# A change to a kernel

A Trainium2 kernel in raw Bass. Each change is traced through the code before it is run; then its result is given, and at the end why.

## The inputs

The reference program's inputs, by name, type and shape:

~~~text
x: float32 [8, 256, 128]
ctx_512: float32 [8, 64, 64]
L0_xattn_Wq: float32 [128, 128]
L0_xattn_bq: float32 [128]
L0_xattn_Wk: float32 [64, 128]
L0_xattn_bk: float32 [128]
L0_xattn_Wv: float32 [64, 128]
L0_xattn_bv: float32 [128]
L0_xattn_Wo: float32 [128, 128]
L0_xattn_bo: float32 [128]
L0_ffn_Wg: float32 [8, 128, 512]
L0_ffn_Wu: float32 [8, 128, 512]
L0_ffn_Wd: float32 [8, 512, 128]
~~~

## The kernel

This version passes the check below. Parts that the changes do not touch are left out, as marked.

~~~python
from contextlib import ExitStack
import concourse.bass as bass
from concourse import mybir
from concourse.alu_op_type import AluOpType as ALU
F32 = mybir.dt.float32
BF16 = mybir.dt.bfloat16
F16 = mybir.dt.float16
I32 = mybir.dt.int32
F32R = mybir.dt.float32r
ACT = mybir.ActivationFunctionType
AX = mybir.AxisListType
P = 128
EPS = 1e-5
X_SCALE = 256.0
W_TOP = 2.0 ** 13
def build(nc, x, ctx_in, Wq, bq, Wk, bk, Wv, bv, Wo, bo, Wg, Wu, Wd, out):
    B, LQ, D = x.shape
    _, LK, DC = ctx_in.shape
    E, _, F = Wg.shape
    H = 16
    DH = D // H
    SCALE = float(DH) ** -0.5
    T = LQ // P
    NT = B * T
    R = 4
    J = H // R
    PAIRS = H // 2
    VC = 2 * DH + 2
    CB = 512 // LQ
    NC = B // CB
    CH = CB * LQ
    FT = F // P
    WE = FT * P
    KT_TILES = B * LK // P
    assert D == P and 2 * LK == P and FT == 4 and CH == 512 and NT == 16
    with ExitStack() as es:
        def sb(name, shape, dt=F32):
            return es.enter_context(nc.sbuf_tensor(name, shape, dt))
        def sem(name):
            return es.enter_context(nc.semaphore(name))
        x_sb = sb("x_sb", [P, NT, D])
        ctx_sb = sb("ctx_sb", [P, KT_TILES, DC])
        wq_sb = sb("wq_sb", [P, D])
        wk_sb = sb("wk_sb", [DC + 1, D])
        wv_sb = sb("wv_sb", [DC + 1, D])
        wo_sb = sb("wo_sb", [P, D])
        bq_sb = sb("bq_sb", [P, 1])
        bo_sb = sb("bo_sb", [P, D])
        w32 = sb("w32", [P, 3, E, WE])
        w16 = sb("w16", [P, 6, E, WE], F16)
        w_op = sb("w_op", [P, R, 3, 32])
        wk_op = sb("wk_op", [DC + 1, R, 3, 32])
        bq_op = sb("bq_op", [P, R])
        ident_op = sb("ident_op", [P, R, 3, 32])
        ident = sb("ident", [P, P])
# ... lines 56 to 61 stand in the diff
        rstd = sb("rstd", [P, NT])
        vare = sb("vare", [P, NT])
        xn = sb("xn", [P, 8, D])
# ... lines 65 to 67 left out
        xh = sb("xh", [P, NC, CH], F16)
        xl = sb("xl", [P, NC, CH], F16)
        ctxT = sb("ctxT", [DC + 1, B, 2, LK])
        q_hi = sb("q_hi", [P, B - CB, LQ], F32R)
        q_lo = sb("q_lo", [P, B - CB, LQ], F32R)
        q_all = w16[:, :, :, :].rearrange("p m e f -> p (m e f)").bitcast(F32R)[:, 0:R * (B - CB) * LQ].rearrange(
            "p (r b q) -> p r b q", r=R, b=B - CB)
        k_rows = sb("k_rows", [P, R, B, LK], F32R)
        v_res = sb("v_res", [P, B, PAIRS, DH])
        v_part = [sb(f"v_part{n}", [P, B, PAIRS, VC], BF16) for n in range(3)]
        q_op = sb("q_op", [P, 2, R, LQ], F32R)
        k_op = [sb(f"k_op{i}", [P, R, J * LK], F32R) for i in range(2)]
        nmax = [sb(f"nmax{i}", [P, 2, T, J]) for i in range(2)]
        nmax_parts = [sb(f"nmax_parts{i}", [P, 2, T, 32]) for i in range(2)]
        prob = [sb(f"prob{i}", [P, 4, LQ]) for i in range(2)]
        p_hi = [sb(f"p_hi{i}", [P, 4, LQ], F16) for i in range(2)]
        p_lo = [sb(f"p_lo{i}", [P, 4, LQ], F16) for i in range(2)]
        rsum = sb("rsum", [P, T, PAIRS, 2])
        o_sb = sb("o_sb", [P, T, H, DH])
        oT = sb("oT", [P, LQ])
        wmaxe = sb("wmaxe", [P, 3, E])
        wmax = sb("wmax", [P, 3])
        wmaxd = sb("wmaxd", [3, 4])
# ... lines 91 to 94 left out
        h32 = [prob[i // 2][:, 2 * (i % 2):2 * (i % 2) + 2, :].rearrange("p r q -> p (r q)") for i in range(4)]
        hh = [p_hi[i // 2][:, 2 * (i % 2):2 * (i % 2) + 2, :].rearrange("p r q -> p (r q)") for i in range(4)]
        hl = [p_lo[i // 2][:, 2 * (i % 2):2 * (i % 2) + 2, :].rearrange("p r q -> p (r q)") for i in range(4)]
# ... lines 98 to 103 stand in the diff
        X2_BANK = (1, 5, 5, 5)
        U = 2 * B
        s_x = [sem(f"x_loaded{c}") for c in range(NC)]
        s_bo, s_rep = sem("bo_loaded"), sem("weight_columns_repeated")
        s_wsc = sem("weights_scaled")
# ... lines 109 to 115 stand in the diff
        s_ctxT_ps, s_ctxT, s_kT_ps, s_v_ps = sem("ctxT_in_psum"), sem("ctxT_copied"), sem("kT_in_psum"), sem("v_in_psum")
        s_kh, s_kl = sem("k_hi_ready"), sem("k_lo_ready")
        s_v1, s_vr, s_v2, s_v3 = sem("v_part1"), sem("v_residue"), sem("v_part2"), sem("v_part3")
        s_bqs = sem("query_scaled")
        s_st, s_mv, s_ve, s_rstd, s_xn = sem("ln1_stats"), sem("ln1_mean_var"), sem("ln1_var_eps"), sem("ln1_rstd"), sem("ln1_rows")
        s_xnT_ps, s_xnT, s_xbo = sem("xnT_in_psum"), sem("xnT_copied"), sem("x_plus_bo")
        s_q_ps, s_qh, s_ql = sem("q_in_psum"), sem("q_hi_ready"), sem("q_lo_ready")
        s_qop = [[sem(f"q_operand_loaded{i}_{h}") for h in range(2)] for i in range(2)]
        s_kop = sem("k_operand_ready")
        s_s_ps, s_nm, s_nmh, s_nml = sem("scores_in_psum"), sem("max_ready"), sem("max_hi"), sem("max_parts")
        s_nmT_ps, s_nmT = sem("maxT_in_psum"), sem("maxT_copied")
        s_st_ps, s_p, s_ph, s_pl = sem("shifted_in_psum"), sem("prob_ready"), sem("prob_hi"), sem("prob_lo")
        s_o_ps, s_rs, s_o = sem("out_in_psum"), sem("sums_inverted"), sem("out_normed")
        s_oT_ps, s_oT, s_wo_ps, s_x1 = sem("oT_in_psum"), sem("oT_copied"), sem("wo_in_psum"), sem("x1_ready")
        s_wmax, s_wmT_ps, s_wm1, s_wd = sem("weight_max"), sem("weight_maxT_in_psum"), sem("weight_max_all"), sem("weight_max_diag")
        s_wb_ps, s_fac = sem("weight_max_in_psum"), sem("factors")
        s_wh, s_wl = sem("weights_hi"), sem("weights_lo")
        s_st2, s_mv2, s_ve2, s_rstd2, s_xn2 = sem("ln2_stats"), sem("ln2_mean_var"), sem("ln2_var_eps"), sem("ln2_rstd"), sem("ln2_rows")
        s_x2_ps, s_xh, s_xl = sem("x2T_in_psum"), sem("x2T_hi"), sem("x2T_lo")
        s_g, s_u, s_sg, s_h, s_hh, s_hl, s_d = (sem("gate_in_psum"), sem("up_in_psum"), sem("silu_ready"), sem("h_ready"),
                                                sem("h_hi"), sem("h_lo"), sem("down_added"))
        s_yT, s_y_ps, s_y, s_out = sem("yT_ready"), sem("y_in_psum"), sem("y_ready"), [sem(f"rows_stored{i}") for i in range(2)]
        x_view = x.rearrange("b (p t) d -> p b t d", t=T)
        out_view = out.rearrange("b (p t) d -> p b t d", t=T)
        x_by_b = x_sb[:, :, :].rearrange("p (b t) d -> p b t d", t=T)
        c_view = ctx_in.rearrange("(n m) k d -> (m k) n d", n=KT_TILES)
        w_view = [Wg.rearrange("e p f -> p e f"), Wu.rearrange("e p f -> p e f"),
                  Wd.rearrange("e (t p) d -> p e t d", p=P)]
# ... lines 144 to 159 stand in the diff
                for r in range(R):
                    rows, b0 = slice(32 * r, 32 * r + 32), CB * (c - 1)
                    for n, src in enumerate((q_hi, q_hi, q_lo)):
                        sp.dma_start(q_all[32 * n:32 * n + 32, r, b0:b0 + CB, :].bitcast(F32),
                                     src[rows, b0:b0 + CB, :].bitcast(F32)).then_inc(s_qall[c - 1], 16)
            def query_operand(b, i, h):
                sp.wait_ge(s_st_ps, b * 2 + (h - 3))
                sp.dma_start(q_op[0:3 * 32, i, 2 * h:2 * h + 2, :].bitcast(F32),
                             q_all[0:3 * 32, 2 * h:2 * h + 2, bass.ds(b - CB, 1), :].rearrange("p r a q -> p r (a q)").bitcast(F32)
                             ).then_inc(s_qop[i][h], 16)
            def chunk_operands(b):
                for i in range(2):
# ... lines 172 to 179 stand in the diff
            sp.wait_ge(s_qall[1], 16 * 3 * R)
            sp.wait_ge(s_qall[2], 16 * 3 * R)
            with sp.Fori(1, B // 2) as n:
                chunk_operands(n * 2)
            for c in range(NC):
                sp.wait_ge(s_y, c + 1)
                sp.dma_start(out_view[:, CB * c:CB * c + CB],
                             y_sb[c % 2].rearrange("p (b t d) -> p b t d", b=CB, t=T)).then_inc(s_out[c % 2], 16)
            for i in range(2):
                sp.wait_ge(s_out[i], 16 * NC // 2)
        @block.gpsimd
        def _(pool):
            pool.memset(ident[:, :], 0.0).then_inc(s_cst, 1)
            pool.wait_ge(s_cst, 1)
            pool.affine_select(out=ident[:, :], in_=ident[:, :], compare_op=ALU.not_equal, fill=1.0, base=0,
                               pattern=[[-1, P]], channel_multiplier=1).then_inc(s_ident, 1)
            pool.memset(half_c[:, :], -0.5).then_inc(s_cst, 1)
            pool.memset(k_rows[:, :, :, :].bitcast(F32), 1.0).then_inc(s_pset, 1)
            for n in range(3):
                pool.memset(v_part[n][:, :, :, :].rearrange("p b r c -> p (b r c)").bitcast(F32), 0.0).then_inc(s_pset, 1)
            for i in range(2):
                pool.memset(nmax_parts[i][:, :, :, :], 0.0).then_inc(s_pset, 1)
            pool.wait_ge(s_cst, 2)
            def root(c):
                pool.wait_ge(s_ve, c + 1)
                pool.tensor_tensor(rstd[:, 4 * c:4 * c + 4], vare[:, 4 * c:4 * c + 4], half_c[:, :], ALU.pow).then_inc(s_rstd, 1)
            def add_bo(c):
# ... lines 207 to 220 stand in the diff
                    pool.wait_ge(s_o_ps, u - 1)
# ... lines 222 to 230 stand in the diff
            def weights_low(e):
                for m in range(3):
                    pool.wait_ge(s_wh, e * 3 + (m + 1))
# ... lines 234 to 239 stand in the diff
                weights_low(e)
            for c in range(2, NC):
# ... lines 242 to 254 stand in the diff
            act.wait_ge(s_wq, 16)
            nc.scalar.mul(w_op[:, :, :, :], wq_sb[:, :].rearrange("p (r a d) -> p r a d", r=R, a=1).to_broadcast([P, R, 3, 32]), SCALE).then_inc(s_bqs, 1)
            act.wait_ge(s_bq_ps, 1)
            nc.scalar.mul(bq_op[0:3 * 32, :], ps[0:3 * 32, 4, 0:R], SCALE).then_inc(s_bqs, 1)
            def key_high(r):
                act.wait_ge(s_kT_ps, r + 1)
                if r == 0:
                    act.wait_ge(s_pset, 1)
                nc.scalar.copy(k_rows[0:3 * 32, r, :, :], ps[0:3 * 32, r, :].rearrange("p (b k) -> p b k", k=LK)).then_inc(s_kh, 1)
            def rows_T(c):
                act.wait_ge(s_xnT_ps, c + 1)
                nc.scalar.copy(xnT[c % 2][:, :], ps[:, XT_BANK[c], :]).then_inc(s_xnT, 1)
            def query_high(c):
                act.wait_ge(s_q_ps, R + c)
                nc.scalar.activation(q_hi[:, CB * (c - 1):CB * c, :], ps[:, Q_BANK[R + c - 1], :].rearrange("p (b q) -> p b q", q=LQ),
                                     ACT.Identity, bias=bqs[:, 0:1]).then_inc(s_qh, 1)
            def first_query_high(r):
                act.wait_ge(s_q_ps, r + 1)
                nc.scalar.activation(q_op[0:3 * 32, :, r, :], ps[0:3 * 32, Q_BANK[r], :].rearrange("p (b q) -> p b q", q=LQ),
# ... lines 274 to 276 left out
            rows_T(0)
            nc.scalar.mul(bqs[:, :], bq_sb[:, :], SCALE).then_inc(s_bqs, 1)
            act.wait_ge(s_bqs, 2)
            nc.scalar.mul(wq_sb[:, :], wq_sb[:, :], SCALE).then_inc(s_bqs, 1)
            key_high(2)
            key_high(3)
            act.wait_ge(s_bqs, 4)
            for r in range(R):
                first_query_high(r)
            rows_T(1)
            act.wait_ge(s_v_ps, 1)
            act.wait_ge(s_pset, 4)
            for n in range(2):
                for j in range(2):
                    half = slice(LK * j, LK * j + LK)
                    nc.scalar.copy(v_part[0][half, 4 * n:4 * n + 4, :, DH * j:DH * j + DH].rearrange("p b r d -> p (b r) d"),
                                   ps[half, 2 + n, :].rearrange("p (r j d) -> p r j d", j=2, d=DH)[:, :, j, :]).then_inc(s_v1, 1)
            query_high(1)
            rows_T(2)
            query_high(2)
            act.wait_ge(s_vr, 4)
            for j in range(2):
# ... lines 299 to 310 stand in the diff
                    act.wait_ge(s_pl, u - 1)
                nc.scalar.activation(prob[h][:, :, :], ps[:, ST_BANK:ST_BANK + 2, :].rearrange("p r (t q) -> p (r t) q", t=2),
                                     ACT.Exp).then_inc(s_p, 1)
# ... lines 314 to 318 left out
            def out_T(b):
                act.wait_ge(s_oT_ps, b + 1)
                nc.scalar.copy(oT[:, :], ps[:, OT_BANK, 0:LQ]).then_inc(s_oT, 1)
            def slot(u, b, v, at):
                exps(u, v % 2, at >= 2)
                if at + 1 < U:
                    shift_rows(u + 1, (v + 1) // 2 % 2, (v + 1) % 2)
# ... lines 326 to 339 stand in the diff
                    weight_high(m, e)
# ... lines 341 to 353 stand in the diff
            def high(i, u):
                act.wait_ge(s_h, i + 1)
                nc.scalar.copy(hh[u], h32[u]).then_inc(s_hh, 1)
            def body(e, fresh, split=False):
                for u in range(FT):
                    i = e * FT + u
# ... lines 360 to 364 left out
                            act.wait_ge(s_d, i - 4)
                        high(i - 1, (u - 1) % 4)
# ... lines 367 to 372 stand in the diff
            body(E - 1, False)
            for c in range(1, NC):
                body(E * c, False)
                if c + 1 < NC:
                    rows_high(c + 1)
                with act.Fori(E * c + 1, E * c + E) as e:
                    body(e, False)
            act.wait_ge(s_d, NC * E * FT - 4)
            high(NC * E * FT - 1, 3)
        @block.vector
# ... lines 383 to 397 stand in the diff
                    nc.vector.bn_stats(stats[:, t, :], x_sb[:, t, :]).then_inc(s_st, 1)
                for t in range(4 * c, 4 * c + 4):
                    dve.wait_ge(s_st, t + 1)
                    nc.vector.bn_aggr(mv[:, t, :], stats[:, t, :]).then_inc(s_mv, 1)
                dve.wait_ge(s_mv, 4 * c + 4)
                nc.vector.tensor_scalar(vare[:, 4 * c:4 * c + 4], mv[:, 4 * c:4 * c + 4, 1], EPS, None, ALU.add).then_inc(s_ve, 1)
            def norm_rows(c):
                dve.wait_ge(s_rstd, c + 1)
                if c >= 2:
                    dve.wait_ge(s_xnT_ps, c - 1)
                for t in range(4 * c, 4 * c + 4):
                    nc.vector.tensor_scalar(xn[:, t % 8, :], x_sb[:, t, :], mv[:, t, 0:1], rstd[:, t:t + 1], ALU.subtract, ALU.mult).then_inc(s_xn, 1)
            def key_low(r):
                dve.wait_ge(s_kh, r + 1)
                nc.vector.tensor_tensor(k_rows[32:64, r, :, :], ps[32:64, r, :].rearrange("p (b k) -> p b k", k=LK),
                                        k_rows[32:64, r, :, :].bitcast(F32), ALU.subtract).then_inc(s_kl, 1)
            def first_query_low(r):
                dve.wait_ge(s_qh, r + 1)
                nc.vector.scalar_tensor_tensor(out=q_op[64:96, :, r, :], in0=ps[64:96, Q_BANK[r], :].rearrange("p (b q) -> p b q", q=LQ),
                                               scalar=bq_op[64:96, r:r + 1], in1=q_op[64:96, :, r, :].bitcast(F32),
                                               op0=ALU.add, op1=ALU.subtract).then_inc(s_ql, 1)
            def query_low(c):
                dve.wait_ge(s_qh, R + c)
                nc.vector.scalar_tensor_tensor(out=q_lo[:, CB * (c - 1):CB * c, :], in0=ps[:, Q_BANK[R + c - 1], :].rearrange("p (b q) -> p b q", q=LQ),
                                               scalar=bqs[:, 0:1], in1=q_hi[:, CB * (c - 1):CB * c, :].bitcast(F32),
                                               op0=ALU.add, op1=ALU.subtract).then_inc(s_ql, 1)
            def key_operand(u, b, i, h, reuse):
                if reuse:
                    dve.wait_ge(s_st_ps, u - 3)
                nc.vector.tensor_tensor(k_op[i][:, 2 * h:2 * h + 2, :].rearrange("p r (j k) -> p r j k", j=J),
                                        k_rows[:, 2 * h:2 * h + 2, bass.ds(b, 1), :].bitcast(F32).to_broadcast([P, 2, J, LK]),
                                        k_mask[:, :].unsqueeze(1).unsqueeze(3).to_broadcast([P, 2, J, LK]), ALU.mult).then_inc(s_kop, 1)
# ... lines 430 to 438 left out
            def value_last():
                dve.wait_ge(s_v2, 2)
                for j in range(2):
                    half = slice(LK * j, LK * j + LK)
                    nc.vector.tensor_tensor(v_part[2][half, :, :, DH * j:DH * j + DH].rearrange("p b r d -> p (b r) d"),
                                            v_res[half, :, :, :].rearrange("p b r d -> p (b r) d"),
                                            v_part[1][half, :, :, DH * j:DH * j + DH].rearrange("p b r d -> p (b r) d"),
# ... lines 446 to 455 left out
            def norm_out(b):
                dve.wait_ge(s_o_ps, b * 2 + 2)
                o_ps = ps[:, O_BANK, 0:T * PAIRS * VC].rearrange("p (t r c) -> p t r c", t=T, c=VC)
                nc.vector.reciprocal(rsum[:, :, :, :], o_ps[:, :, :, 2 * DH:VC]).then_inc(s_rs, 1)
                dve.wait_ge(s_rs, b + 1)
                for t in range(T):
                    nc.vector.tensor_tensor(o_sb[:, t, :, :].rearrange("p (r j) d -> p r j d", j=2),
                                            o_ps[:, t, :, 0:2 * DH].rearrange("p r (j d) -> p r j d", j=2),
                                            rsum[:, t, :, :].unsqueeze(3).to_broadcast([P, PAIRS, 2, DH]), ALU.mult).then_inc(s_o, 1)
            def residual(b):
                dve.wait_ge(s_wo_ps, b + 1)
                nc.vector.tensor_tensor(x1[:, bass.ds(b * T, T), :], ps[:, OT_BANK, LQ:2 * LQ].rearrange("p (t d) -> p t d", t=T),
                                        xbo[:, bass.ds(b * T, T), :], ALU.add).then_inc(s_x1, 1)
            def weight_scale(m, e):
                nc.vector.tensor_scalar(w32[:, m, bass.ds(e, 1), :], w32[:, m, bass.ds(e, 1), :], wscale[:, m:m + 1], None, ALU.mult).then_inc(s_wsc, 1)
            def weights_low0():
                for m in range(3):
# ... lines 473 to 478 stand in the diff
                for t in range(4):
                    nc.vector.bn_aggr(mv[:, t, :], stats[:, t, :]).then_inc(s_mv2, 1)
                dve.wait_ge(s_mv2, c * 4 + 4)
                nc.vector.tensor_scalar(vare[:, 4 * c:4 * c + 4], mv[:, 0:4, 1], EPS, None, ALU.add).then_inc(s_ve2, 1)
                if c > 0:
                    dve.wait_ge(s_x2_ps, c)
            def norm2_rows(c):
                dve.wait_ge(s_rstd2, c + 1)
                for t in range(4):
                    nc.vector.tensor_scalar(xn[:, t, :], x1[:, c * 4 + t, :], mv[:, t, 0:1], rstd[:, c * 4 + t:c * 4 + t + 1],
                                            ALU.subtract, ALU.mult).then_inc(s_xn2, 1)
            def rows_low(c):
                dve.wait_ge(s_xh, c + 1)
                nc.vector.scalar_tensor_tensor(out=xl[:, c, :], in0=ps[:, X2_BANK[c], :], scalar=X_SCALE,
                                               in1=xh[:, c, :], op0=ALU.mult, op1=ALU.subtract).then_inc(s_xl, 1)
            def weights_max(e):
                nc.vector.tensor_reduce(wmaxe[:, :, bass.ds(e, 1)], w32[:, :, bass.ds(e, 1), :], AX.X, ALU.max,
                                        apply_absolute_value=True).then_inc(s_wme, 1)
            def slot(u, b, v, at):
                if v % 2 == 1 and at >= 5:
                    residual(b - 2)
                if v % 2 == 1 and at >= 3:
                    norm_out(b - 1)
                if at + 2 < U:
                    row_max(u + 2, v % 2)
# ... lines 504 to 559 stand in the diff
            nc.vector.tensor_scalar(wexp[:, :].bitcast(I32), wmax[:, :].bitcast(I32), 0x7F800000, None, ALU.bitwise_and).then_inc(s_wm1, 1)
            dve.wait_ge(s_wm1, 3)
# ... lines 562 to 564 left out
            nc.vector.tensor_scalar(fac[:, 0:1], wexp[:, 0:1], 1.0 / (W_TOP * X_SCALE), None, ALU.mult).then_inc(s_wm1, 1)
            nc.vector.tensor_scalar(fac[:, 1:2], fac[:, 4:5], 0.5 / (W_TOP * X_SCALE), None, ALU.mult).then_inc(s_wm1, 1)
            nc.vector.tensor_scalar(fac[:, 3:4], wexp[:, 0:1], wexp[:, 1:2], 2.0 / W_TOP, ALU.mult, ALU.mult).then_inc(s_wm1, 1)
            dve.wait_ge(s_wm1, 8)
            nc.vector.tensor_scalar(fac[:, 2:3], fac[:, 3:4], wexp[:, 2:3], None, ALU.mult).then_inc(s_fac, 1)
# ... lines 570 to 581 stand in the diff
                nc.vector.scalar_tensor_tensor(out=h32[u], in0=ps[:, 2 + u % 2, :], scalar=fac[:, 1:2],
                                               in1=sg[u], op0=ALU.mult, op1=ALU.mult).then_inc(s_h, 1)
# ... lines 584 to 586 left out
            def y_out(c):
                dve.wait_ge(s_d, (c + 1) * (E * FT))
# ... lines 589 to 597 left out
            def body(e, fresh=False, c=None, split=False):
                for u in range(FT):
                    i = e * FT + u
# ... lines 601 to 605 left out
                    if c is not None:
                        if u == 1 and c > 0:
                            y_out(c - 1)
                        if u == 1 and c + 1 < NC:
                            norm2(c + 1)
                        if u == 2 and c + 1 < NC:
                            norm2_rows(c + 1)
                if c is not None:
                    if c > 0:
                        y_add(c - 1)
# ... lines 616 to 621 stand in the diff
            for c in range(1, NC):
                body(E * c, False, c)
                with dve.Fori(E * c + 1, E * c + E) as e:
                    body(e)
            low(NC * E * FT - 1, 3)
            y_out(NC - 1)
            y_add(NC - 1)
# ... lines 629 to 634 stand in the diff
            mm.then_inc(s_ctxT_ps, 1)
            pe.wait_ge(s_rep, 2)
            pe.wait_ge(s_bqr, 16)
            for r in range(R):
                mm = nc.tensor.matmul(ps[0:3 * 32, 4, r:r + 1], ident_op[:, r, :, :].rearrange("p a d -> p (a d)"), bq_sb[:, :], start=True, stop=True)
            mm.then_inc(s_bq_ps, 1)
            def keys(r):
                nc.tensor.matmul(ps[0:3 * 32, r, :], wk_op[:, r, :, :].rearrange("p a d -> p (a d)"), ctxT[:, :, 0, :], start=True, stop=True).then_inc(s_kT_ps, 1)
            def rows_T(c):
                pe.wait_ge(s_xn, 4 * c + 4)
                for t in range(4):
                    mm = nc.tensor.transpose(ps[:, XT_BANK[c], P * t:P * t + P], xn[:, (4 * c + t) % 8, :], ident[:, :])
                mm.then_inc(s_xnT_ps, 1)
            def first_queries(r):
                nc.tensor.matmul(ps[0:3 * 32, Q_BANK[r], :], w_op[:, r, :, :].rearrange("p a d -> p (a d)"), xnT[0][:, :], start=True, stop=True).then_inc(s_q_ps, 1)
            def queries(c):
                pe.wait_ge(s_xnT, c + 1)
                nc.tensor.matmul(ps[:, Q_BANK[R + c - 1], :], wq_sb[:, :], xnT[c % 2][:, :], start=True, stop=True).then_inc(s_q_ps, 1)
            def scores(u, i, h, reuse):
# ... lines 654 to 656 left out
                for t in range(T):
                    for r in range(2):
                        mm = nc.tensor.matmul(ps[:, 2 * h + r, J * LK * t:J * LK * (t + 1)], q_op[0:3 * 32, i, 2 * h + r, P * t:P * t + P],
                                              k_op[i][0:3 * 32, 2 * h + r, :], start=True, stop=True)
                mm.then_inc(s_s_ps, 1)
            def maxima_T(u, h):
                pe.wait_ge(s_nml, u + 1)
                for r in range(2):
                    for t in range(T):
                        mm = nc.tensor.transpose(ps[0:32, 2 * h, LQ * r + P * t:LQ * r + P * t + P], nmax_parts[h][:, r, t, :], ident[:, :])
                mm.then_inc(s_nmT_ps, 1)
            def shifted(u, i, h, reuse):
# ... lines 669 to 671 left out
                for r in range(2):
                    for t in range(2):
                        mm = nc.tensor.matmul(ps[:, ST_BANK + r, LQ * t:LQ * t + LQ], k_op[i][:, 2 * h + r, P * t:P * t + P],
                                              q_op[:, i, 2 * h + r, :], start=True, stop=True)
                mm.then_inc(s_st_ps, 1)
            def values(u, b, h, reuse):
                pe.wait_ge(s_ph, u + 1)
                pe.wait_ge(s_pl, u + 1)
                if reuse and h == 0:
                    pe.wait_ge(s_o, b * T)
                for t in range(T):
                    for r in range(4):
                        c0 = (t * PAIRS + 4 * h + r) * VC
                        terms = [(p_hi, 0), (p_hi, 1), (p_hi, 2), (p_lo, 0), (p_lo, 1), (p_lo, 2)]
                        for k, (part, n) in enumerate(terms):
                            mm = nc.tensor.matmul(ps[:, O_BANK, c0:c0 + VC], part[h][:, r, P * t:P * t + P],
                                                  v_part[n][:, bass.ds(b, 1), 4 * h + r, :].rearrange("p a c -> p (a c)"),
                                                  start=(k == 0), stop=(k == len(terms) - 1))
                mm.then_inc(s_o_ps, 1)
            def out_T(b):
                pe.wait_ge(s_o, b * T + T)
                for t in range(T):
                    mm = nc.tensor.transpose(ps[:, OT_BANK, P * t:P * t + P], o_sb[:, t, :, :].rearrange("p h d -> p (h d)"), ident[:, :])
                mm.then_inc(s_oT_ps, 1)
            def project(b):
                pe.wait_ge(s_oT, b + 1)
# ... lines 698 to 703 stand in the diff
                    if at >= 2:
                        pe.wait_ge(s_qop[1 - i][h], n * 16 + 16 * i)
                    scores(u + 2, 1 - i, h, True)
                if at + 1 < U:
                    shifted(u + 1, (v + 1) // 2 % 2, (v + 1) % 2, True)
                if h == 0 and at >= 4:
                    project(b - 2)
                if at >= 1:
                    values(u - 1, b - 1 + h, 1 - h, h == 1 and at >= 3)
                if at + 2 < U:
                    maxima_T(u + 2, h)
                if h == 1 and at >= 3:
                    out_T(b - 1)
            pe.wait_ge(s_ctxT, 2)
            pe.wait_ge(s_vset, 1)
            keys(0)
            keys(1)
            rows_T(0)
# ... lines 722 to 724 left out
            pe.wait_ge(s_bqs, 2)
            for r in range(R):
                first_queries(r)
# ... lines 728 to 733 stand in the diff
            for b in range(B):
# ... lines 735 to 747 stand in the diff
            queries(3)
            pe.wait_ge(s_ql, R + NC - 1)
# ... lines 750 to 753 left out
            for u in range(4):
                slot(u, u // 2, u, u, 0)
# ... lines 756 to 771 stand in the diff
                nc.tensor.matmul(dst, ws_hi, hi, start=start, stop=False)
                nc.tensor.matmul(dst, ws_hi, lo, start=False, stop=False)
                return nc.tensor.matmul(dst, ws_lo, hi, start=False, stop=stop)
            def gate_up(i, c, e, u, fresh, arriving):
# ... lines 776 to 780 left out
                three(ps[:, u % 2, :], 0, e, cols, xh[:, c, :], xl[:, c, :], True, True).then_inc(s_g, 1)
# ... lines 782 to 785 left out
                three(ps[:, 2 + u % 2, :], 1, e, cols, xh[:, c, :], xl[:, c, :], True, True).then_inc(s_u, 1)
# ... lines 787 to 789 left out
            def body(c, e, first=False, arriving=False):
                fresh = c == 0 and first
                for u in range(FT):
                    i = (c * E + e) * FT + u
                    gate_up(i, c, e, u, fresh and u < 2, arriving and u == 0)
                    if u < 2:
                        if not fresh:
                            down(i - 2, (E - 1) if first else e - 1, u + 2, False, first and u == 1)
# ... lines 798 to 803 left out
            def rows_back(c):
                pe.wait_ge(s_yT, c + 1)
                if c > 0:
                    pe.wait_ge(s_y, c)
# ... lines 808 to 826 stand in the diff
                    rows2_T(c + 1)
                with pe.Fori(1, E) as e:
                    body(c, e, arriving=(c == 0))
            last = NC * E * FT
            down(last - 2, E - 1, 2, False, False)
            down(last - 1, E - 1, 3, False, True)
            rows_back(NC - 1)
# ... lines 834 to 849 left out
~~~

## The check

Each version is built for the chip and then run in the instruction-level simulator with its race detector on. The run must end, and the outputs must be finite and agree with the reference within bounds. A version can fail by a data race, a semaphore race, a deadlock, NaN or inf, wrong values, a read of memory that it has not written, or a refusal by the build. The simulator fills memory that was never written with NaN and refuses most reads of bytes that still belong to an earlier tile. The race detector takes semaphore waits and drains, with what follows from them, as order. Queue order serves between TensorE's matmuls and transposes, except in the row-tile case below; on another engine it does not order a compute instruction's write after an earlier compute instruction's read, whatever the distance. It also counts as data races, when nothing orders them, two engines on one PSUM bank and 32-partition quadrant, reads included; two matmuls from different row tiles of one tiling mode into one bank and quadrant; and two Pool instructions in which different Q7 cores both read or both write the same 16 partitions, the cores being counted from each operand's start partition. A wait on an engine's compute instruction covers its earlier compute instructions. Most reads of SBUF or PSUM bytes last written under another tensor's name are refused, padding included.

## Change 1, to the kernel above

~~~diff
--- before.py
+++ after.py
@@ -56,6 +56,7 @@
         k_mask = sb("k_mask", [P, J])
         ones3 = sb("ones3", [3, P])
         half_c = sb("half_c", [P, 4])
+        silu_c = sb("silu_c", [P, 4])
         bqs = sb("bqs", [P, 1])
         stats = sb("stats", [P, NT, 6])
         mv = sb("mv", [P, NT, 2])
@@ -98,6 +99,8 @@
         yT = v_res[:, :, :, :].rearrange("p b r d -> p (b r d)")
         y_sb = [sb("y_sb", [P, CH])[:, :], xn[:, 4:8, :].rearrange("p t d -> p (t d)")]
         ps = es.enter_context(nc.psum_tensor("ps", [P, 8, 512], F32))
+        s_table = sem("table_loaded")
+        WARM = 16
         ST_BANK, O_BANK, OT_BANK = 4, 6, 7
         XT_BANK = (6, 4, 6, 4)
         Q_BANK = (4, 5, 7, 6, 5, 7, 5)
@@ -109,7 +112,7 @@
         s_wme = sem("expert_weight_max")
         s_qall = [sem(f"query_rows_loaded{c}") for c in range(1, NC)]
         s_ctx, s_wq, s_small = sem("ctx_loaded"), sem("wq_loaded"), sem("small_loaded")
-        s_w = sem("ffn_weights_loaded")
+        s_w = [sem(f"ffn_weights_loaded{n}") for n in range(E // 2)]
         s_ident, s_cst, s_pset, s_vset, s_mask = (sem("identity_set"), sem("constants_set"), sem("operands_cleared"), sem("ones_set"),
                                                   sem("mask_set"))
         s_bq_ps, s_bqr, s_wv, s_wo = sem("bq_in_psum"), sem("bq_loaded"), sem("wv_loaded"), sem("wo_loaded")
@@ -144,16 +147,29 @@
         block = es.enter_context(nc.Block())
         @block.sync
         def _(sp):
-            sp.dma_start(x_by_b[:, 0:CB], x_view[:, 0:CB]).then_inc(s_x[0], 16)
+            def rows(c):
+                sp.dma_start(x_by_b[:, CB * c:CB * c + CB], x_view[:, CB * c:CB * c + CB]).then_inc(s_x[c], 16)
+            def weights(e):
+                for m in range(3):
+                    dst = w32[:, m, e:e + 2, :]
+                    if m == 2:
+                        dst = dst.rearrange("p e (t d) -> p e t d", t=FT)
+                    sp.dma_start(dst, w_view[m][:, e:e + 2]).then_inc(s_w[e // 2], 16)
+            sp.dma_start(ctx_sb[:, :, :], c_view).then_inc(s_ctx, 16)
+            rows(0)
+            sp.dma_start(wk_sb[0:DC, :], Wk).then_inc(s_small, 16)
+            sp.dma_start(wk_sb[DC:DC + 1, :], bk.rearrange("(a d) -> a d", a=1)).then_inc(s_small, 16)
+            sp.dma_start(bq_sb[:, :], bq.rearrange("(d a) -> d a", a=1)).then_inc(s_bqr, 16)
             sp.dma_start(wq_sb[:, :], Wq).then_inc(s_wq, 16)
-            for c in range(1, NC):
-                sp.dma_start(x_by_b[:, CB * c:CB * c + CB], x_view[:, CB * c:CB * c + CB]).then_inc(s_x[c], 16)
+            rows(1)
+            sp.dma_start(wv_sb[0:DC, :], Wv).then_inc(s_wv, 16)
+            sp.dma_start(wv_sb[DC:DC + 1, :], bv.rearrange("(a d) -> a d", a=1)).then_inc(s_wv, 16)
+            rows(2)
+            rows(3)
+            for e in range(0, E, 2):
+                weights(e)
+            sp.dma_start(bo_sb[:, :], bo.partition_broadcast(P)).then_inc(s_bo, 16)
             sp.dma_start(wo_sb[:, :], Wo).then_inc(s_wo, 16)
-            def weights(m):
-                dst = w32[:, m, :, :]
-                if m == 2:
-                    dst = dst.rearrange("p e (t d) -> p e t d", t=FT)
-                sp.dma_start(dst, w_view[m]).then_inc(s_w, 16)
             def query_rows(c):
                 sp.wait_ge(s_qh, R + c)
                 sp.wait_ge(s_ql, R + c)
@@ -172,8 +188,6 @@
                     for h in range(2):
                         query_operand(b + i, i, h)
             query_rows(1)
-            for m in range(3):
-                weights(m)
             query_rows(2)
             query_rows(3)
             sp.wait_ge(s_qall[0], 16 * 3 * R)
@@ -207,14 +221,11 @@
                 pool.wait_ge(s_xn, 4 * c + 4)
                 pool.tensor_tensor(xbo[:, 4 * c:4 * c + 4, :], x_sb[:, 4 * c:4 * c + 4, :],
                                    bo_sb[:, :].unsqueeze(1).to_broadcast([P, 4, D]), ALU.add).then_inc(s_xbo, 1)
-            root(0)
-            root(1)
+            for c in range(NC):
+                root(c)
             pool.wait_ge(s_bo, 16)
-            add_bo(0)
-            for c in range(2, NC):
-                root(c)
-                add_bo(c - 1)
-            add_bo(NC - 1)
+            for c in range(NC):
+                add_bo(c)
             def prob_low(u, h, reuse):
                 pool.wait_ge(s_ph, u + 1)
                 if reuse:
@@ -222,9 +233,10 @@
                 pool.tensor_tensor(p_lo[h][:, :, :], prob[h][:, :, :], p_hi[h][:, :, :], ALU.subtract).then_inc(s_pl, 1)
             for h in range(2):
                 prob_low(h, h, False)
-            with pool.Fori(1, B) as b:
+            with pool.Fori(1, B - 1) as b:
                 for h in range(2):
                     prob_low(b * 2 + h, h, True)
+            prob_low(U - 2, 0, True)
             def root2(c):
                 pool.wait_ge(s_ve2, c + 1)
                 pool.tensor_tensor(rstd[:, 4 * c:4 * c + 4], vare[:, 4 * c:4 * c + 4], half_c[:, :], ALU.pow).then_inc(s_rstd2, 1)
@@ -234,6 +246,7 @@
                     pool.tensor_tensor(w16[:, 3 + m, bass.ds(e, 1), :], w32[:, m, bass.ds(e, 1), :], w16[:, m, bass.ds(e, 1), :],
                                        ALU.subtract).then_inc(s_wl, 1)
             root2(0)
+            prob_low(U - 1, 1, True)
             weights_low(1)
             root2(1)
             with pool.Fori(2, E) as e:
@@ -242,13 +255,8 @@
                 root2(c)
         @block.scalar
         def _(act):
-            act.dma_start(ctx_sb[:, :, :], c_view).then_inc(s_ctx, 16)
-            act.dma_start(wk_sb[0:DC, :], Wk).then_inc(s_small, 16)
-            act.dma_start(wk_sb[DC:DC + 1, :], bk.rearrange("(a d) -> a d", a=1)).then_inc(s_small, 16)
-            act.dma_start(bq_sb[:, :], bq.rearrange("(d a) -> d a", a=1)).then_inc(s_bqr, 16)
-            act.dma_start(wv_sb[0:DC, :], Wv).then_inc(s_wv, 16)
-            act.dma_start(wv_sb[DC:DC + 1, :], bv.rearrange("(a d) -> a d", a=1)).then_inc(s_wv, 16)
-            act.dma_start(bo_sb[:, :], bo.partition_broadcast(P)).then_inc(s_bo, 16)
+            act.wait_ge(s_cst, 2)
+            nc.scalar.activation(silu_c[:, :], half_c[:, :], ACT.Exp).then_inc(s_table, 1)
             act.wait_ge(s_ctxT_ps, 1)
             for m in range(2):
                 nc.scalar.copy(ctxT[0:DC, :, m, :], ps[0:DC, 7, :].rearrange("p (b k) -> p b k", k=LK)).then_inc(s_ctxT, 1)
@@ -299,12 +307,13 @@
                 half = slice(LK * j, LK * j + LK)
                 nc.scalar.copy(v_part[1][half, :, :, DH * j:DH * j + DH].rearrange("p b r d -> p (b r) d"),
                                v_res[half, :, :, :].rearrange("p b r d -> p (b r) d")).then_inc(s_v2, 1)
-            rows_T(3)
-            query_high(3)
             def shift_rows(u, i, h):
                 act.wait_ge(s_nmT_ps, u + 1)
                 nc.scalar.copy(q_op[3 * 32:P, i, 2 * h:2 * h + 2, :],
                                ps[0:32, 2 * h, :].rearrange("p (r q) -> p r q", r=2)).then_inc(s_nmT, 1)
+            shift_rows(0, 0, 0)
+            rows_T(3)
+            query_high(3)
             def exps(u, h, reuse):
                 act.wait_ge(s_st_ps, u + 1)
                 if reuse:
@@ -326,14 +335,21 @@
                 if v % 2 == 0 and at >= 4:
                     out_T(b - 2)
                 high_part(u, v % 2, at >= 2)
-            shift_rows(0, 0, 0)
+            def rows_high(c):
+                act.wait_ge(s_x2_ps, c + 1)
+                nc.scalar.activation(xh[:, c, :], ps[:, X2_BANK[c], :], ACT.Copy, scale=X_SCALE).then_inc(s_xh, 1)
             for u in range(4):
                 slot(u, u // 2, u, u)
             with act.Fori(1, U // 4 - 1) as n:
                 for v in range(4):
                     slot(n * 4 + v, n * 2 + v // 2, v, 4 + v)
-            for u in range(U - 4, U):
-                slot(u, u // 2, u % 4, u)
+            slot(U - 4, B - 2, 0, U - 4)
+            slot(U - 3, B - 2, 1, U - 3)
+            rows_high(0)
+            slot(U - 2, B - 1, 2, U - 2)
+            slot(U - 1, B - 1, 3, U - 1)
+            act.wait_ge(s_table, 1)
+            nc.scalar.activation(silu_c[:, :], half_c[:, :], ACT.Silu).then_inc(s_table, 1)
             out_T(B - 2)
             def weights(e):
                 for m in range(3):
@@ -341,13 +357,7 @@
             def weight_high(m, e):
                 act.wait_ge(s_wsc, e * 3 + (m + 1))
                 nc.scalar.copy(w16[:, m, bass.ds(e, 1), :], w32[:, m, bass.ds(e, 1), :]).then_inc(s_wh, 1)
-            def rows_high(c):
-                act.wait_ge(s_x2_ps, c + 1)
-                nc.scalar.activation(xh[:, c, :], ps[:, X2_BANK[c], :], ACT.Copy, scale=X_SCALE).then_inc(s_xh, 1)
-            rows_high(0)
-            act.wait_ge(s_fac, 1)
             weights(0)
-            out_T(B - 1)
             def silu(i, u):
                 act.wait_ge(s_g, i + 1)
                 nc.scalar.activation(sg[u], ps[:, u % 2, :], ACT.Silu, scale=fac[:, 0:1]).then_inc(s_sg, 1)
@@ -367,6 +377,7 @@
                     if split and u < 3:
                         weight_high(u, e + 1)
             body(0, True, True)
+            out_T(B - 1)
             rows_high(1)
             with act.Fori(1, E - 1) as e:
                 body(e, False, True)
@@ -383,15 +394,10 @@
         def _(dve):
             nc.vector.memset(ctxT[DC:DC + 1, :, :, :], 1.0).then_inc(s_vset, 1)
             nc.vector.memset(ones3[:, :], 1.0).then_inc(s_vset, 1)
-            dve.wait_ge(s_small, 32)
-            nc.vector.tensor_copy(wk_op[:, :, :, :], wk_sb[:, :].rearrange("p (r a d) -> p r a d", r=R, a=1).to_broadcast([DC + 1, R, 3, 32])).then_inc(s_rep, 1)
             dve.wait_ge(s_ident, 1)
             nc.vector.tensor_copy(ident_op[:, :, :, :], ident[:, :].rearrange("p (r a d) -> p r a d", r=R, a=1).to_broadcast([P, R, 3, 32])).then_inc(s_rep, 1)
             nc.vector.tensor_reduce(k_mask[0:3 * 32, :], ident[0:3 * 32, :].rearrange("p (a j d) -> p j a d", j=J, d=DH), AX.XY, ALU.add).then_inc(s_mask, 1)
             nc.vector.tensor_reduce(k_mask[3 * 32:P, :], ident[3 * 32:P, :].rearrange("p (n c) -> p c n", c=J), AX.X, ALU.add).then_inc(s_mask, 1)
-            dve.wait_ge(s_pset, 4)
-            for j in range(2):
-                nc.vector.memset(v_part[0][LK * j:LK * j + LK, :, :, 2 * DH + j], 1.0).then_inc(s_vset, 1)
             def norm_stats(c):
                 dve.wait_ge(s_x[c], 16)
                 for t in range(4 * c, 4 * c + 4):
@@ -473,6 +479,7 @@
                     dve.wait_ge(s_wh, m + 1)
                     nc.vector.tensor_tensor(w16[:, 3 + m, 0, :], w32[:, m, 0, :], w16[:, m, 0, :], ALU.subtract).then_inc(s_wl, 1)
             def norm2(c):
+                dve.wait_ge(s_x1, CB * (c + 1))
                 for t in range(4):
                     nc.vector.bn_stats(stats[:, t, :], x1[:, c * 4 + t, :]).then_inc(s_st2, 1)
                 dve.wait_ge(s_st2, c * 4 + 4)
@@ -504,56 +511,60 @@
                 if at + 4 < U:
                     key_operand(u + 4, b + 2, v // 2, v % 2, True)
             norm_stats(0)
+            dve.wait_ge(s_small, 32)
+            nc.vector.tensor_copy(wk_op[:, :, :, :], wk_sb[:, :].rearrange("p (r a d) -> p r a d", r=R, a=1).to_broadcast([DC + 1, R, 3, 32])).then_inc(s_rep, 1)
+            dve.wait_ge(s_pset, 4)
+            for j in range(2):
+                nc.vector.memset(v_part[0][LK * j:LK * j + LK, :, :, 2 * DH + j], 1.0).then_inc(s_vset, 1)
             norm_rows(0)
             key_low(0)
+            norm_stats(1)
             key_low(1)
-            norm_stats(1)
+            norm_stats(2)
             key_low(2)
+            norm_rows(1)
             key_low(3)
             dve.wait_ge(s_mask, 2)
             dve.wait_ge(s_kl, R)
             key_operand(0, 0, 0, 0, False)
+            norm_stats(3)
             first_query_low(0)
             first_query_low(1)
             key_operand(1, 0, 0, 1, False)
             first_query_low(2)
             first_query_low(3)
-            norm_rows(1)
+            norm_rows(2)
             dve.wait_ge(s_pset, 6)
             row_max(0, 0)
+            norm_rows(3)
             value_residue()
             query_low(1)
-            norm_stats(2)
-            norm_rows(2)
             row_max(1, 1)
             query_low(2)
             value_last()
-            norm_stats(3)
-            norm_rows(3)
             query_low(3)
             key_operand(2, 1, 1, 0, False)
             key_operand(3, 1, 1, 1, False)
             for u in range(4):
                 slot(u, u // 2, u, u)
             dve.wait_ge(s_xbo, NC)
-            dve.wait_ge(s_w, 16 * 3)
+            for n in range(E // 2):
+                dve.wait_ge(s_w[n], 48)
             with dve.Fori(1, U // 4 - 1) as n:
                 for v in range(4):
                     slot(n * 4 + v, n * 2 + v // 2, v, 4 + v)
                     weights_max(n * 4 + (v - 4))
             slot(U - 4, B - 2, 0, U - 4)
+            norm2(0)
+            slot(U - 3, B - 2, 1, U - 3)
             dve.wait_ge(s_wme, E)
             nc.vector.tensor_reduce(wmax[:, :], wmaxe[:, :, :], AX.X, ALU.max).then_inc(s_wmax, 1)
-            slot(U - 3, B - 2, 1, U - 3)
-            slot(U - 2, B - 1, 2, U - 2)
-            dve.wait_ge(s_x1, CB)
-            norm2(0)
-            slot(U - 1, B - 1, 3, U - 1)
             norm2_rows(0)
             dve.wait_ge(s_wmT_ps, 1)
             nc.vector.tensor_reduce(wmaxd[:, 3:4], ps[0:3, 0, 0:P], AX.X, ALU.max).then_inc(s_wm1, 1)
             dve.wait_ge(s_wm1, 1)
             nc.vector.tensor_scalar(wmaxd[:, 0:3], ident[0:3, 0:3], wmaxd[:, 3:4], None, ALU.mult).then_inc(s_wd, 1)
+            rows_low(0)
             dve.wait_ge(s_wb_ps, 1)
             nc.vector.tensor_scalar(wmax[:, :], ps[:, 0, LQ:LQ + 3], 1e-30, 1e30, ALU.max, ALU.min).then_inc(s_wm1, 1)
             dve.wait_ge(s_wm1, 2)
@@ -570,12 +581,10 @@
             dve.wait_ge(s_fac, 1)
             for m in range(3):
                 weight_scale(m, 0)
-            rows_low(0)
+            slot(U - 1, B - 1, 3, U - 1)
+            weights_low0()
             residual(B - 2)
             norm_out(B - 1)
-            weights_low0()
-            residual(B - 1)
-            dve.wait_ge(s_x1, B)
             def hidden(i, u):
                 dve.wait_ge(s_u, i + 1)
                 dve.wait_ge(s_sg, i + 1)
@@ -616,6 +625,7 @@
                     if c + 1 < NC:
                         rows_low(c + 1)
             body(0, True, 0, True)
+            residual(B - 1)
             with dve.Fori(1, E - 1) as e:
                 body(e, split=True)
             body(E - 1)
@@ -629,6 +639,8 @@
         @block.tensor
         def _(pe):
             pe.wait_ge(s_ident, 1)
+            for _ in range(WARM):
+                nc.tensor.transpose(ps[:, 5, 0:P], ident[:, :], ident[:, :])
             pe.wait_ge(s_ctx, 16)
             for n in range(KT_TILES):
                 mm = nc.tensor.transpose(ps[0:DC, 7, P * n:P * n + P], ctx_sb[:, n, :], ident[:, :])
@@ -698,6 +710,11 @@
                 for t in range(T):
                     mm = nc.tensor.matmul(ps[:, OT_BANK, LQ + D * t:LQ + D * t + D], oT[:, P * t:P * t + P], wo_sb[:, :], start=True, stop=True)
                 mm.then_inc(s_wo_ps, 1)
+            def rows2_T(c):
+                pe.wait_ge(s_xn2, c * 4 + 4)
+                for t in range(4):
+                    mm = nc.tensor.transpose(ps[:, X2_BANK[c], P * t:P * t + P], xn[:, t, :], ident[:, :])
+                mm.then_inc(s_x2_ps, 1)
             def slot(u, b, v, at, n):
                 i, h = v // 2, v % 2
                 if at + 2 < U:
@@ -728,6 +745,8 @@
             pe.wait_ge(s_ql, 1)
             rows_T(1)
             pe.wait_ge(s_ql, 2)
+            pe.wait_ge(s_bqs, 4)
+            queries(1)
             scores(0, 0, 0, False)
             pe.wait_ge(s_kl, R)
             pe.wait_ge(s_wv, 32)
@@ -735,13 +754,11 @@
                 mm = nc.tensor.matmul(ps[:, 2 + b // 4, P * (b % 4):P * (b % 4) + P], ctxT[:, b, :, :].rearrange("p m k -> p (m k)"),
                                       wv_sb[:, :], start=True, stop=True)
             mm.then_inc(s_v_ps, 1)
-            pe.wait_ge(s_bqs, 4)
-            queries(1)
             pe.wait_ge(s_ql, R)
+            rows_T(2)
+            queries(2)
             pe.wait_ge(s_vr, 4)
             scores(1, 0, 1, False)
-            rows_T(2)
-            queries(2)
             maxima_T(0, 0)
             rows_T(3)
             pe.wait_ge(s_ql, R + 1)
@@ -756,16 +773,17 @@
             with pe.Fori(1, U // 4 - 1) as n:
                 for v in range(4):
                     slot(n * 4 + v, n * 2 + v // 2, v, 4 + v, n)
-            for u in range(U - 4, U - 1):
-                slot(u, u // 2, u % 4, u, U // 4 - 1)
+            slot(U - 4, B - 2, 0, U - 4, U // 4 - 1)
+            slot(U - 3, B - 2, 1, U - 3, U // 4 - 1)
             pe.wait_ge(s_wmax, 1)
             nc.tensor.transpose(ps[0:3, 0, 0:P], wmax[:, :], ident[:, :]).then_inc(s_wmT_ps, 1)
+            rows2_T(0)
+            slot(U - 2, B - 1, 2, U - 2, U // 4 - 1)
+            pe.wait_ge(s_wd, 1)
+            nc.tensor.matmul(ps[:, 0, LQ:LQ + 3], ones3[0:3, :], wmaxd[0:3, 0:3], start=True, stop=True).then_inc(s_wb_ps, 1)
             slot(U - 1, B - 1, 3, U - 1, U // 4 - 1)
-            def rows2_T(c):
-                pe.wait_ge(s_xn2, c * 4 + 4)
-                for t in range(4):
-                    mm = nc.tensor.transpose(ps[:, X2_BANK[c], P * t:P * t + P], xn[:, t, :], ident[:, :])
-                mm.then_inc(s_x2_ps, 1)
+            project(B - 2)
+            values(U - 1, B - 1, 1, False)
             def three(dst, m, e, cols, hi, lo, start, stop):
                 ws_hi = w16[:, m, bass.ds(e, 1), cols].rearrange("p a c -> p (a c)")
                 ws_lo = w16[:, 3 + m, bass.ds(e, 1), cols].rearrange("p a c -> p (a c)")
@@ -808,19 +826,14 @@
                 for t in range(4):
                     mm = nc.tensor.transpose(ps[:, 6, P * t:P * t + P], yT[:, P * t:P * t + P], ident[:, :])
                 mm.then_inc(s_y_ps, 1)
-            rows2_T(0)
-            pe.wait_ge(s_wd, 1)
-            nc.tensor.matmul(ps[:, 0, LQ:LQ + 3], ones3[0:3, :], wmaxd[0:3, 0:3], start=True, stop=True).then_inc(s_wb_ps, 1)
-            project(B - 2)
-            values(U - 1, B - 1, 1, False)
-            out_T(B - 1)
-            project(B - 1)
-            pe.wait_ge(s_x1, B)
             pe.wait_ge(s_xl, 1)
             for c in range(NC):
                 if c > 0:
                     pe.wait_ge(s_xl, c + 1)
                 body(c, 0, first=True, arriving=(c == 0))
+                if c == 0:
+                    out_T(B - 1)
+                    project(B - 1)
                 if c > 0:
                     rows_back(c - 1)
                 if c + 1 < NC:
~~~

### Trace

1. The diff, hunk by hunk:
 - `silu_c` [P, 4], `s_table` and `WARM` are added; `s_w` becomes E//2 semaphores.
 - SP now issues all input loads. FFN weights go in expert pairs into `w32`, ahead of `query_rows(1)`.
 - Pool runs all `root`, then all `add_bo`. `prob_low(U - 2, ...)` is peeled before `root2(0)`, `prob_low(U - 1, ...)` after it.
 - ACT loses its DMAs and gains an early Exp and a later Silu on `silu_c`. `shift_rows(0,0,0)` comes before `rows_T(3)`, `rows_high(0)` sits between slots U-3 and U-2, and `out_T(B - 1)` follows `body(0)`.
 - DVE start order changes. `norm2` waits on `s_x1`; `norm2(0)`, `norm2_rows(0)` and `rows_low(0)` come before slot U-1; slot U-2 is dropped; `residual(B - 1)` follows `body(0)`.
 - PE gets warm transposes in bank 5, earlier `queries(1)`, `rows_T(2)`, `queries(2)` and `rows2_T(0)`, and a later `out_T`/`project(B - 1)`.

2. Sizes. Two halves of `LQ` fill a 512 column bank in `shifted`, so LQ=256, T=2, CB=2, NC=4, B=8, U=16. `weights_max(n * 4 + (v - 4))` with n=1,2 covers 0..7, so E=8. `silu_c` adds 16 bytes per partition, so space is no concern.

3. Loads. Is any wait short? `s_small` gets 32, `s_wv` 32, `s_ctx` 16, `s_bqr` 16. Each `s_w[n]` gets three DMAs, 48, and DVE waits for 48 on each of four. The pair slices e, e+1 for e=0,2,4,6 cover all eight experts. Each wait asks for the full count, which the Trainium skill requires before DMA data may be used. Whether a left-out definition aliases `w32` is not visible.

4. Table warmers. `act.wait_ge(s_cst, 2)` follows the memsets of `ident` and `half_c`, so `half_c` is written. The second write of `silu_c` follows `act.wait_ge(s_table, 1)`. Closed.

5. Warm transposes. `ident` is covered by `pe.wait_ge(s_ident, 1)`. Bank 5 is next written by `first_queries(1)`, also on PE, and its readers wait on `s_q_ps`. The skill has PE matmuls complete in program order. Closed.

6. DVE and PE start. Does earlier `queries(1)` overwrite a live bank 5? `pe.wait_ge(s_ql, 2)` follows `first_query_low(1)`, which itself waited for ACT. It needs `s_xnT` 2, from ACT `rows_T(1)` after the four first queries; PE has issued those and `rows_T(1)`. `wq_sb` scaling is covered by `s_bqs` 4.
 `rows_T(2)` in bank 6 comes after `s_ql` 4, so `first_query_low(3)` is done. `queries(2)` in bank 7 is covered likewise. It needs ACT `rows_T(2)`, which stands behind `s_v_ps` 1 and `query_high(1)`, both already issued by PE.
 `norm_rows(2)` needs `s_xnT_ps` 1 and `norm_rows(3)` needs 2; `rows_T(0)` and `rows_T(1)` supply them. `norm_rows(3)` needs `s_rstd` 4, and `norm_stats(3)` comes before it. No cycle.

7. `shift_rows(0, 0, 0)` before ACT `rows_T(3)`: PE issues `maxima_T(0, 0)` before its own `rows_T(3)`, and `row_max(0, 0)` is on DVE before `value_residue`. No cycle here either.

8. Pool start. `root(3)` needs `s_ve` 4 and `add_bo(3)` needs `s_xn` 16. Neither depends on `prob_low`, so running the roots first is safe. DVE waits for `s_xbo` only after slot 3, before the first residual at slot 5.

9. Is the dropped DVE slot 14 a loss? There v=2, so `v % 2 == 1` is false. `at + 2 < U` is 16<16 and `at + 4 < U` is 18<16, both false. The slot was empty.

10. `norm2(0)` after DVE slot 12 waits for `s_x1` 2. Residuals 0 and 1 ran in slots 5 and 7, so it passes. `s_ve2` reaches 1.

11. Tail, Pool. The loop `pool.Fori(1, B - 1)` runs b=1..6, u=2..13. Then `prob_low(U - 2, 0, True)` is u=14 and executes `pool.wait_ge(s_ph, u + 1)`, that is `s_ph` >= 15. Only then comes `root2(0)`, the first increment of `s_rstd2`.

12. Tail, ACT. `s_ph` comes from `high_part`, called once at the end of each ACT `slot`. Its body is left out, but PE `values` and Pool `prob_low` both wait for u+1 per u, which fits one increment per slot. The ACT order is:
 `slot(U - 3, B - 2, 1, U - 3)`
 `rows_high(0)`
 `slot(U - 2, B - 1, 2, U - 2)`
 After slot 13 the semaphore stands at 14. `rows_high(0)` then waits: `act.wait_ge(s_x2_ps, c + 1)`, that is 1. The fifteenth increment lies behind it.

13. Can `s_x2_ps` reach 1 without it? Its only increment is in `rows2_T`, and `rows2_T(0)` first does `pe.wait_ge(s_xn2, c * 4 + 4)`, value 4. `s_xn2` is incremented only in `norm2_rows`, whose first line is `dve.wait_ge(s_rstd2, c + 1)`, value 1. `s_rstd2` is incremented only in `root2`, and `root2(0)` is behind the Pool wait of step 11.
 The chain closes: ACT `rows_high(0)` waits for PE `rows2_T(0)`, which waits for DVE `norm2_rows(0)`, then Pool `root2(0)`, then Pool `prob_low(14)`, then `s_ph` 15, then ACT slot 14, which stands behind `rows_high(0)`. The skill gives ScalarE a strict FIFO queue, and a blocked wait on its stream holds what follows. Pool's `root2(0)` likewise comes after its blocked wait.

14. Is the cycle reached? DVE slot 13 supplies `row_max(15)`; PE slot 13 issues `scores(15)`, `shifted(14)`, `values(12)` and `maxima_T(15)`. `values(12)` needs `s_ph` 13 and `s_pl` 13, both available. So the engines arrive at these waits, and no count can rise further.

15. Remaining places. `norm2(1)` would need `s_x1` 4, `norm2(2)` 6 and `norm2(3)` 8. The moved `residual(B - 1)` after `body(0)` meets the last in time. The moved `out_T(B - 1)` on ACT and PE both come after the first expert body. These lie beyond the stop.

16. Weighing. The start-up reorder closes on its waits; no race is seen before the tail. The cycle in step 13 does not depend on timing. Forecast: the run hangs at ACT `rows_high(0)`, with Pool at `s_ph` 15, DVE at `s_rstd2` 1 and PE at `s_xn2` 4.

Verdict before the run: it deadlocks (chance of passing: 3 in 100).

### Result

The version deadlocked.

~~~text
DeadlockException: Deadlock detected!
simulate(): machine quiescent with 26 timeline(s) still parked — deadlock:
  core 0 I-1295: parked on SemWait { wait: SyncWait { sync_type: semaphore, id: 183, ant_name: Some("ln2_rstd"), wait_mode: sem_ge_imm, wait_value: Some(1), wait_reg: None }, receive_overhead_ns: 7 }
  core 0 I-182: parked on SemWait { wait: SyncWait { sync_type: semaphore, id: 197, ant_name: Some("y_ready"), wait_mode: sem_ge_imm, wait_value: Some(1), wait_reg: None }, receive_overhead_ns: 0 }
  core 0 I-249: parked on SemWait { wait: SyncWait { sync_type: semaphore, id: 163, ant_name: Some("prob_hi"), wait_mode: sem_ge_imm, wait_value: Some(15), wait_reg: None }, receive_overhead_ns: 8 }
[cut]
~~~

## Trying a fix

Step 13 found this cycle. The printed waits are its members: `ln2_rstd` >= 1 is DVE `norm2_rows(0)`, and `prob_hi` >= 15 is Pool `prob_low(14)`. `y_ready` >= 1 is only SP's output wait. The rest is cut. Running `root2(0)` before `prob_low(14)` breaks it and leaves ACT `rows_high(0)` early.

~~~diff
--- before.py
+++ after.py
@@ -237,5 +237,4 @@
                 for h in range(2):
                     prob_low(b * 2 + h, h, True)
-            prob_low(U - 2, 0, True)
             def root2(c):
                 pool.wait_ge(s_ve2, c + 1)
@@ -247,4 +246,5 @@
                                        ALU.subtract).then_inc(s_wl, 1)
             root2(0)
+            prob_low(U - 2, 0, True)
             prob_low(U - 1, 1, True)
             weights_low(1)
~~~

`root2(0)` then needs only `s_ve2` 1, which `norm2(0)` supplies after DVE slot 12. ACT `rows_high(0)` can pass, slot 14 raises `s_ph` to 15, and `prob_low(14)` serves PE slot 15. Order and total of `s_pl` are unchanged, and no space is added. The risk is a later fault in the moved tail, such as bank 7 around `out_T(B - 1)`, whose neighbours in `down` are left out. The traced waits close, so passing is likely. Chance of passing: 80 in 100.

The patched version passed the check.

The run confirms that the order `root2(0)`, `prob_low(U - 2, 0, True)` opens the cycle, and that nothing it hid fails the check; the patched version was not run on a chip. This cures the fault. It gives up `prob_low(14)` ahead of `root2(0)`. By the code, ACT `rows_high(0)` after slot U-2 would also do, untested. "needs only `s_ve2` 1" speaks of the wait inside `root2(0)`. In Pool's order `root2(0)` also stands behind `prob_low(13)`, which waits for `s_ph` 14; ACT slot 13 supplies that before `rows_high(0)`.

## Why change 1 failed

The rule comes from the code: streams that each run in order must not wait in a circle, each for an increment that the next one issues only after its own blocked wait.

The original kernel also ran `root2(0)` after every `prob_low`, but its ACT finished all sixteen slots before `rows_high(0)`, so every `s_ph` increment came first.

A chip would hang too; the Trainium skill's hang page lists unsatisfiable semaphore waits among the usual causes. Not run there.

The trace in hindsight. The forecast of the trace was right. Step 13 decided it, on the counts of steps 11 and 12: `s_ph` 14 reached, 15 wanted. The ACT and PE ends of the cycle rest on the code. Step 12 took one `s_ph` increment per `high_part` from the waits, because that body is left out; a wait parked at 15 fits it. Step 3's doubt about an alias of `w32` is answered only in that the patched version, with the same loads, passed. The start-up reorderings of steps 6 to 8 and the moves of step 15 stand unchanged in that version too. No second fault showed.

To carry over. When a stage is moved earlier between pipeline slots on one engine, follow its wait back through every engine. Check that no producer on the way first waits for a slot that the moved stage now precedes.
